# A change to a kernel

A Trainium2 kernel in raw Bass. Each change is traced through the code before it is run; then its result is given, and at the end why.

## The inputs

From the reference program:

~~~python
kernel_name = 'mk_seq_preln_d4_jaxref_r8_8ac91a'
~~~

The reference program's inputs, by name, type and shape:

~~~text
L0_attn_x: float32 [1, 2048, 128]
L0_attn_ln1_g: float32 [128]
L0_attn_ln1_b: float32 [128]
L0_attn_in_proj_w: float32 [128, 512]
L0_attn_conv_w: float32 [256, 1, 4]
L0_attn_conv_b: float32 [256]
L0_attn_x_proj_w: float32 [256, 40]
L0_attn_dt_proj_w: float32 [8, 256]
L0_attn_dt_proj_b: float32 [256]
L0_attn_A_log: float32 [256, 16]
L0_attn_D: float32 [256]
L0_attn_out_proj_w: float32 [256, 128]
L0_attn_ln2_g: float32 [128]
L0_attn_ln2_b: float32 [128]
L0_attn_ffn_w1: float32 [128, 512]
L0_attn_ffn_b1: float32 [512]
L0_attn_ffn_w2: float32 [512, 128]
L0_attn_ffn_b2: float32 [128]
L0_ffn_gate_w: float32 [128, 8]
L0_ffn_gate_b: float32 [8]
L0_ffn_w1: float32 [8, 128, 512]
L0_ffn_b1: float32 [8, 512]
L0_ffn_w2: float32 [8, 512, 128]
L0_ffn_b2: float32 [8, 128]
L1_attn_Wq: float32 [128, 128]
L1_attn_bq: float32 [128]
L1_attn_Wk: float32 [128, 128]
L1_attn_bk: float32 [128]
L1_attn_Wv: float32 [128, 128]
L1_attn_bv: float32 [128]
L1_attn_gamma: float32 [1]
L1_ffn_router_w: float32 [8, 128]
L1_ffn_w_gate: float32 [8, 128, 512]
L1_ffn_w_up: float32 [8, 128, 512]
L1_ffn_w_down: float32 [8, 512, 128]
L2_attn_Wq: float32 [128, 128]
L2_attn_bq: float32 [128]
L2_attn_Wk: float32 [128, 128]
L2_attn_bk: float32 [128]
L2_attn_Wv: float32 [128, 128]
L2_attn_bv: float32 [128]
L2_attn_Wo: float32 [128, 128]
L2_attn_bo: float32 [128]
L2_ffn_gate_w: float32 [128, 8]
L2_ffn_gate_b: float32 [8]
L2_ffn_w1: float32 [8, 128, 128]
L2_ffn_b1: float32 [8, 128]
L2_ffn_w2: float32 [8, 128, 128]
L2_ffn_b2: float32 [8, 128]
L2_ffn_w3: float32 [8, 128, 128]
L2_ffn_b3: float32 [8, 128]
L3_attn_w_qkv: float32 [128, 384]
L3_attn_w_o: float32 [128, 128]
L3_ffn_w1_w: float32 [512, 128]
L3_ffn_w1_s: float32 [512]
L3_ffn_w2_w: float32 [512, 128]
L3_ffn_w2_s: float32 [512]
L3_ffn_h1_w: float32 [512, 512]
L3_ffn_h1_s: float32 [512]
L3_ffn_h2_w: float32 [512, 512]
L3_ffn_h2_s: float32 [512]
L3_ffn_w3_w: float32 [128, 512]
L3_ffn_w3_s: float32 [128]
~~~

## The kernel

This version passes the check below. Parts that the changes do not touch are left out, as marked.

~~~python
from contextlib import ExitStack
import concourse.bass as bass
from concourse import mybir
F32 = mybir.dt.float32
BF16 = mybir.dt.bfloat16
U32 = mybir.dt.uint32
ALU = mybir.AluOpType
ACT = mybir.ActivationFunctionType
AX = mybir.AxisListType
ENGINE = mybir.EngineType
EVERY_ENGINE = [ENGINE.PE, ENGINE.Activation, ENGINE.Pool, ENGINE.DVE, ENGINE.SP]
P = 128
CT = 4
CW = CT * P
# ... lines 15 to 18 left out
class Core:
# ... lines 20 to 49 left out
    def sb(self, name, shape, dt=F32, ctx=None):
        return (ctx or self.ctx).enter_context(self.nc.sbuf_tensor(name, shape, dt))
    def sem(self, name):
        handle = self.nc.alloc_semaphore(name=name)
        self.part_sems.append(handle)
        return handle
# ... lines 56 to 62 left out
    def norm_vector(self, L, c):
# ... lines 64 to 77 left out
        for i in range(CT):
            last = v.tensor_scalar(self.xn[:, i, :], tile(i), self.meanvar[:, i, 0:1], self.rstd[:, i:i + 1],
                                   ALU.subtract, ALU.mult)
        last.then_inc(self.ln_xn, 1)
    def norm_pool(self, L):
        self.nc.gpsimd.wait_ge(self.ln_ve, L + 1)
        self.nc.gpsimd.tensor_tensor(self.rstd[:], self.veps[:], self.mhalf[:, 0:CT], ALU.pow)\
            .then_inc(self.ln_rs, 1)
    def norm_tensor(self, L):
        pe = self.nc.tensor
        pe.wait_ge(self.ln_xn, L + 1)
        if not isinstance(L, int) or L > 0:
            pe.wait_ge(self.ln_ev, L)
        for i in range(CT):
            last = pe.transpose(self.bank[7][:, i * P:(i + 1) * P], self.xn[:, i, :], self.ident[:])
        last.then_inc(self.ln_tr, 1)
    def norm_scalar(self, L, dst):
        self.nc.scalar.wait_ge(self.ln_tr, L + 1)
        self.nc.scalar.activation(dst, self.bank[7][:], ACT.Copy).then_inc(self.ln_ev, 1)
def constants(k):
    nc = k.nc
    loaded, zeroed, made = k.sem("x_loaded"), k.sem("const_zeroed"), k.sem("const_made")
    with nc.Block() as block:
        @block.sync
        def _(sp):
            sp.dma_start(k.X[:], k.t["x"].rearrange("(t p) d -> p t d", p=P)).then_inc(loaded, 16)
            sp.wait_ge(loaded, 16)
        @block.gpsimd
        def _(pool):
            nc.gpsimd.memset(k.ident[:], 0.0)
            nc.gpsimd.memset(k.ones[:], 1.0)
            nc.gpsimd.memset(k.mhalf[:], -0.5).then_inc(zeroed, 1)
            pool.wait_ge(zeroed, 1)
            nc.gpsimd.affine_select(out=k.ident[:], in_=k.ident[:], compare_op=ALU.not_equal, fill=1.0, base=0,
                                    pattern=[[-1, P]], channel_multiplier=1).then_inc(made, 1)
        @block.vector
        def _(dve):
            dve.wait_ge(made, 1)
            nc.vector.tensor_copy(k.identb[:], k.ident[:])
def mamba(k):
    nc, t, N, C = k.nc, k.t, k.N, k.C
    DI = t["in_proj_w"].shape[1] // 2
    H = DI // P
    NS = t["A_log"].shape[1]
    R = t["dt_proj_w"].shape[0]
    FB = t["ffn_w1"].shape[1] // P
    KC = t["conv_w"].shape[1]
    PAD = KC - 1
    L0 = k.L
    bank = k.bank
    tmp = ExitStack()
    sb = lambda name, shape, dt=F32: k.sb(name, shape, dt, tmp)
    with tmp:
        inw = sb("inw", [P, 2 * DI])
        g1 = sb("g1", [P, 1])
        b1 = sb("b1", [P, 1])
        g2 = sb("g2", [P, 1])
        b2 = sb("b2", [P, 1])
        cw = sb("cw", [P, H, KC])
        cb = sb("cb", [P, H])
        xpw = sb("xpw", [P, H, R + 2 * NS])
        xpw3 = sb("xpw3", [P, H, 3, 2 * NS])
        dtw = sb("dtw", [R, DI])
        dtb = sb("dtb", [P, H])
        A = sb("A", [P, H, NS])
        Dp = sb("Dp", [P, H])
        outw = sb("outw", [P, H, P])
        w1 = sb("m_w1", [P, FB * P])
        w1b = sb("m_w1b", [P, FB])
        w2 = sb("m_w2", [P, FB, P])
        w2b = sb("m_w2b", [1, P])
        xo = sb("xo", [P, k.T, P])
        xi = sb("xi", [P, H, PAD + N])
        sz = sb("sz", [P, H, N])
        xc = sb("xc", [P, H, N])
        dt = sb("dt", [P, H, N])
        dtx = sb("dtx", [P, H, N])
        BC3 = sb("BC3", [96, N], BF16)
        sel = sb("sel", [96, 2 * NS, P], BF16)
        rt1 = sb("rt1", [96, CW])
        rt2 = sb("rt2", [96, CW])
        hib = sb("hib", [96, CW], BF16)
        midb = sb("midb", [96, CW], BF16)
        lr = sb("lr", [R, CW])
        dBx = sb("dBx", [P, 2, H, CW])
# ... lines 163 to 168 stand in the diff
        s_r2 = k.sem("m_r2")
        s_ve2 = k.sem("m_ve2")
        s_xo = k.sem("m_xo")
        s_un = k.sem("m_un")
        s_in = k.sem("m_in")
        s_inev = k.sem("m_inev")
        s_cv = k.sem("m_conv")
        s_xc = k.sem("m_xc")
        s_xd = k.sem("m_xd")
        s_xde = k.sem("m_xde")
        s_bc = k.sem("m_bc")
        s_dtm = k.sem("m_dtm")
        s_dta = k.sem("m_dta")
        s_sp = k.sem("m_softplus")
        s_dt = k.sem("m_dt")
        s_dtx = k.sem("m_dtx")
        s_A = k.sem("m_A")
        wloads = [
            (inw[:], t["in_proj_w"]), (g1[:], t["ln1_g"].rearrange("(p o) -> p o", o=1)),
            (b1[:], t["ln1_b"].rearrange("(p o) -> p o", o=1)), (g2[:], t["ln2_g"].rearrange("(p o) -> p o", o=1)),
            (b2[:], t["ln2_b"].rearrange("(p o) -> p o", o=1)),
            (cw[:], t["conv_w"].rearrange("(h p) k -> p h k", p=P)),
            (cb[:], t["conv_b"].rearrange("(h p) -> p h", p=P)),
            (xpw[:], t["x_proj_w"].rearrange("(h p) k -> p h k", p=P)),
            (dtw[:], t["dt_proj_w"]), (dtb[:], t["dt_proj_b"].rearrange("(h p) -> p h", p=P)),
            (A[:], t["A_log"].rearrange("(h p) n -> p h n", p=P)), (Dp[:], t["D"].rearrange("(h p) -> p h", p=P)),
            (outw[:], t["out_proj_w"].rearrange("(h p) d -> p h d", p=P)),
            (w1[:], t["ffn_w1"]), (w1b[:], t["ffn_b1"].rearrange("(f p) -> p f", p=P)),
            (w2[:], t["ffn_w2"].rearrange("(f p) d -> p f d", p=P)),
            (w2b[:], t["ffn_b2"].rearrange("(o d) -> o d", o=1)),
        ]
        with nc.Block() as block:
            @block.sync
            def _(sp):
                with nc.allow_non_contiguous_dma(reason="small weights"):
                    for dst, src in wloads:
                        sp.dma_start(dst, src).then_inc(wl, 16)
            @block.gpsimd
            def _(pool):
                nc.gpsimd.memset(sel[:], 0.0)
                nc.gpsimd.memset(state[:], 0.0)
                nc.gpsimd.memset(xi[:, :, 0:PAD], 0.0).then_inc(sel0, 1)
                pool.wait_ge(sel0, 1)
                for part in range(3):
                    last = nc.gpsimd.affine_select(out=sel[:], in_=sel[:], compare_op=ALU.not_equal, fill=1.0,
                                                   base=-32 * part, pattern=[[-1, 2 * NS], [0, P]],
                                                   channel_multiplier=1)
                    last.then_inc(selm, 1)
                    pool.wait_ge(selm, part + 1)
                for c in range(C):
                    k.norm_pool(L0 + c)
                    pool.wait_ge(s_ve2, c + 1)
                    nc.gpsimd.tensor_tensor(r2[:], r2[:], k.mhalf[:, 0:CT], ALU.pow).then_inc(s_r2, 1)
            @block.vector
            def _(dve):
                dve.wait_ge(wl, 16 * len(wloads))
                for p in range(3):
                    last = nc.vector.tensor_copy(xpw3[:, :, p, :], xpw[:, :, R:R + 2 * NS])
                last.then_inc(s_A, 1)
                def norm(c):
                    L = L0 + c
                    v = nc.vector
                    tile = lambda i: k.X[:, c * CT + i, :]
                    for i in range(CT):
                        last = v.bn_stats(k.stats[:, i, :], tile(i))
                    last.then_inc(k.ln_st, 1)
                    v.wait_ge(k.ln_st, L + 1)
                    for i in range(CT):
                        last = v.bn_aggr(k.meanvar[:, i, :], k.stats[:, i, :])
                    last.then_inc(k.ln_mv, 1)
                    v.wait_ge(k.ln_mv, L + 1)
                    v.tensor_scalar(k.veps[:], k.meanvar[:, :, 1], EPS, None, ALU.add).then_inc(k.ln_ve, 1)
                    v.wait_ge(k.ln_rs, L + 1)
                    for i in range(CT):
                        last = v.tensor_scalar(xo[:, c * CT + i, :], tile(i), k.meanvar[:, i, 0:1],
                                               k.rstd[:, i:i + 1], ALU.subtract, ALU.mult)
                    last.then_inc(s_xo, 1)
                    v.tensor_tensor(r2[:], k.meanvar[:, :, 1], k.rstd[:], ALU.mult).then_inc(s_un, 1)
                    v.wait_ge(s_un, 3 * c + 1)
                    v.tensor_tensor(r2[:], r2[:], k.rstd[:], ALU.mult).then_inc(s_un, 1)
# ... lines 249 to 254 left out
                    for i in range(CT):
                        last = v.tensor_scalar(k.xn[:, i, :], xo[:, c * CT + i, :], r2[:, i:i + 1], None, ALU.mult)
                    last.then_inc(k.ln_xn, 1)
                    v.nop().then_inc(s_un, 1)
                def conv(c):
                    a = PAD + c * CW
                    for hh in range(H):
                        acc = xc[:, hh, c * CW:(c + 1) * CW]
                        dve.wait_ge(s_inev, 2 * H * c + hh + 1)
                        n0 = KC * (c * H + hh)
                        nc.vector.tensor_scalar(acc, xi[:, hh, a - PAD:a - PAD + CW], cw[:, hh, 0:1],
                                                cb[:, hh:hh + 1], ALU.mult, ALU.add).then_inc(s_cv, 1)
                        for j in range(1, KC):
                            dve.wait_ge(s_cv, n0 + j)
                            nc.vector.scalar_tensor_tensor(
                                out=acc, in0=xi[:, hh, a - PAD + j:a - PAD + j + CW], scalar=cw[:, hh, j:j + 1],
                                in1=acc, op0=ALU.mult, op1=ALU.add).then_inc(s_cv, 1)
# ... lines 272 to 297 left out
                for c in range(C):
                    cs = slice(c * CW, (c + 1) * CW)
                    dve.wait_ge(s_sp, 2)
                    nc.vector.tensor_tensor(dt[:, :, cs], dt[:, :, cs], dtx[:, :, cs], ALU.add).then_inc(s_dt, 1)
                    dve.wait_ge(s_dt, c + 1)
                    nc.vector.tensor_tensor(dtx[:, :, cs], dt[:, :, cs], xc[:, :, cs], ALU.mult)
            @block.tensor
            def _(pe):
                pe.wait_ge(wl, 16 * len(wloads))
                pe.wait_ge(s_A, 1)
                def branches(c):
                    k.norm_tensor(L0 + c)
                    pe.wait_ge(k.ln_ev, L0 + c + 1)
                    if c:
                        pe.wait_ge(s_inev, 2 * H * c)
                    for b in range(2 * H):
                        nc.tensor.matmul(bank[b][:], inw[:, b * P:(b + 1) * P], k.xnT[:, c * CW:(c + 1) * CW],
                                         start=True, stop=True).then_inc(s_in, 1)
                def b_c_rank(c):
                    cs = slice(c * CW, (c + 1) * CW)
                    pe.wait_ge(s_xc, c + 1)
                    if c:
                        pe.wait_ge(s_bc, 8 * c)
                    for hh in range(H):
                        last = nc.tensor.matmul(bank[4][0:96, :], xpw3[:, hh].rearrange("p a b -> p (a b)"),
                                                xc[:, hh, cs], start=(hh == 0), stop=(hh == H - 1))
                    last.then_inc(s_xd, 1)
                    for hh in range(H):
                        last = nc.tensor.matmul(bank[5][0:R, :], xpw[:, hh, 0:R], xc[:, hh, cs],
                                                start=(hh == 0), stop=(hh == H - 1))
                    last.then_inc(s_xd, 1)
                def steps_dt(c):
                    pe.wait_ge(s_bc, 8 * c + 8)
                    for hh in range(H):
                        if hh or c:
                            pe.wait_ge(s_dta, 2 * (c * H + hh))
                        nc.tensor.matmul(bank[6][:], dtw[:, hh * P:(hh + 1) * P], lr[:], start=True, stop=True)\
                            .then_inc(s_dtm, 1)
                branches(0)
                for c in range(C + 1):
                    if c + 1 < C:
                        branches(c + 1)
                    if c:
                        steps_dt(c - 1)
                    if c < C:
                        b_c_rank(c)
            @block.scalar
            def _(act):
                act.wait_ge(wl, 16 * len(wloads))
                act.wait_ge(sel0, 1)
                def take_branches(c):
                    cs = slice(c * CW, (c + 1) * CW)
                    act.wait_ge(k.ln_tr, L0 + c + 1)
                    nc.scalar.activation(k.xnT[:, cs], bank[7][:], ACT.Identity, bias=b1[:], scale=g1[:])\
                        .then_inc(k.ln_ev, 1)
                    for b in range(2 * H):
                        act.wait_ge(s_in, 2 * H * c + b + 1)
                        if b < H:
                            nc.scalar.activation(xi[:, b, PAD + c * CW:PAD + (c + 1) * CW], bank[b][:], ACT.Copy)\
                                .then_inc(s_inev, 1)
                        else:
                            nc.scalar.activation(sz[:, b - H, cs], bank[b][:], ACT.Silu).then_inc(s_inev, 1)
                def take_dt(c):
                    cs = slice(c * CW, (c + 1) * CW)
                    for hh in range(H):
                        act.wait_ge(s_dtm, c * H + hh + 1)
                        nc.scalar.activation(dt[:, hh, cs], bank[6][:], ACT.Relu, bias=dtb[:, hh:hh + 1])\
                            .then_inc(s_dta, 1)
                        nc.scalar.activation(dtx[:, hh, cs], bank[6][:], ACT.Abs, bias=dtb[:, hh:hh + 1])\
                            .then_inc(s_dta, 1)
                take_branches(0)
                for c in range(C + 1):
                    if c + 1 < C:
                        take_branches(c + 1)
                    if c:
                        take_dt(c - 1)
                    if c < C:
                        cs = slice(c * CW, (c + 1) * CW)
                        act.wait_ge(s_cv, KC * H * (c + 1))
                        nc.scalar.activation(xc[:, :, cs], xc[:, :, cs], ACT.Silu).then_inc(s_xc, 1)
                act.wait_ge(s_dta, 2 * H * C)
                nc.scalar.activation(dtx[:], dtx[:], ACT.Exp, scale=-1.0).then_inc(s_sp, 1)
                nc.scalar.activation(A[:], A[:], ACT.Exp).then_inc(s_A, 1)
                act.wait_ge(s_sp, 1)
                nc.scalar.activation(dtx[:], dtx[:], ACT.Ln, bias=1.0).then_inc(s_sp, 1)
                act.wait_ge(s_A, 2)
                nc.scalar.mul(A[:], A[:], -1.0)
        k.L += C
        q_b = k.sem("q_b")
        q_c = k.sem("q_c")
# ... lines 388 to 393 stand in the diff
        q_y = k.sem("q_y")
        q_yc = k.sem("q_yc")
        q_yg = k.sem("q_yg")
        yT = sb("yT", [P, H, CW])
        o_mm = k.sem("o_mm")
        o_x1 = k.sem("o_x1")
        x1 = xo
        assert H == 2
        U = C * NS
        cols = lambda c: slice(c * CW, (c + 1) * CW)
        decay_bank = lambda u, hh: bank[2 * (u % 2) + hh]
        sum_bank = lambda hh: bank[4 + hh]
        b_bank, c_bank = bank[6], bank[7]
        def wait(engine, sem, count):
            if count > 0:
                engine.wait_ge(sem, count)
        with nc.Block() as block:
            @block.tensor
            def _(pe):
# ... lines 413 to 418 stand in the diff
                        wait(pe, o_x1, c)
                    nc.tensor.matmul(c_bank[:], sel[:, NS + n, :], BC3[:, cols(c)], start=True, stop=True)\
                        .then_inc(q_c, 1)
                def y_sum(u):
                    c, n = divmod(u, NS)
                    if n == 0:
                        wait(pe, q_yc, H * c)
                    pe.wait_ge(q_hC, u + 1)
                    for hh in range(H):
                        last = nc.tensor.matmul(sum_bank(hh)[:], k.ident[:], hC[:, u % 2, hh, :],
                                                start=(n == 0), stop=(n == NS - 1))
                    last.then_inc(q_y, 1)
                def project(c):
                    pe.wait_ge(q_yg, c + 1)
                    pe.wait_ge(q_cs, (c + 1) * NS)
                    for i in range(CT):
                        for hh in range(H):
                            last = nc.tensor.matmul(c_bank[:, i * P:(i + 1) * P], yT[:, hh, i * P:(i + 1) * P],
                                                    outw[:, hh, :], start=(hh == 0), stop=(hh == H - 1))
                    last.then_inc(o_mm, 1)
                spread(0)
                for u in range(U):
                    c, n = divmod(u, NS)
                    if n < NS - 1:
                        spread(u + 1)
                    if n:
                        y_sum(u - 1)
                    if n == NS - 1:
                        y_sum(u)
                        project(c)
                        if c + 1 < C:
                            spread(u + 1)
            @block.scalar
            def _(act):
# ... lines 453 to 458 stand in the diff
                    for hh in range(H):
                        nc.scalar.activation(decay_bank(u, hh)[:], dt[:, hh, cols(c)], ACT.Exp,
                                             scale=A[:, hh, n:n + 1]).then_inc(q_dA, 1)
                    if u >= 2:
                        keep_state(u - 2)
# ... lines 464 to 469 stand in the diff
            def _(dve):
                v = nc.vector
                def gated(c):
                    dve.wait_ge(q_y, (c + 1) * NS)
                    for hh in range(H):
                        v.scalar_tensor_tensor(out=yT[:, hh, :], in0=xc[:, hh, cols(c)], scalar=Dp[:, hh:hh + 1],
                                               in1=sum_bank(hh)[:], op0=ALU.mult, op1=ALU.add).then_inc(q_yc, 1)
                    dve.wait_ge(q_yc, H * (c + 1))
                    v.tensor_tensor(yT[:], yT[:], sz[:, :, cols(c)], ALU.mult).then_inc(q_yg, 1)
                def residual(c):
# ... lines 480 to 503 stand in the diff
                    nc.gpsimd.tensor_tensor(hC[:, u % 2], h[:, u % 2], Cs[:, u % 2, None, :].to_broadcast([P, H, CW]),
                                            ALU.mult).then_inc(q_hC, 1)
        hT = [dtx[:].rearrange("p h n -> p (h n)")[:, b * FB * CW:(b + 1) * FB * CW].rearrange("p (f w) -> p f w", f=FB)
              for b in range(2)]
        f_x = k.sem("f_x")
        f_cp = k.sem("f_cp")
        f_h = k.sem("f_h")
        f_ev = k.sem("f_ev")
        f_y = k.sem("f_y")
        L1 = k.L
        with nc.Block() as block:
            @block.gpsimd
            def _(pool):
                for c in range(C):
                    k.norm_pool(L1 + c)
            @block.vector
            def _(dve):
                for c in range(C):
                    xt = k.X[:, c * CT:(c + 1) * CT, :]
                    nc.vector.tensor_tensor(xt, xt, x1[:, c * CT:(c + 1) * CT, :], ALU.add).then_inc(f_x, 1)
                keep, k.X = k.X, x1
                for c in range(C):
                    k.norm_vector(L1 + c, c)
                k.X = keep
                for c in range(C):
                    dve.wait_ge(f_x, c + 1)
                    dve.wait_ge(f_y, c + 1)
                    xt = k.X[:, c * CT:(c + 1) * CT, :]
                    nc.vector.tensor_tensor(xt, bank[4 + c % 2][:].rearrange("p (i d) -> p i d", i=CT), xt, ALU.add)\
                        .then_inc(f_cp, 1)
            @block.tensor
            def _(pe):
                for c in range(C):
                    k.norm_tensor(L1 + c)
                    pe.wait_ge(k.ln_ev, L1 + c + 1)
                    for f in range(FB):
                        if c:
                            pe.wait_ge(f_ev, (c - 1) * FB + f + 1)
                        nc.tensor.matmul(bank[f][:], w1[:, f * P:(f + 1) * P], k.xnT[:, c * CW:(c + 1) * CW],
                                         start=True, stop=True).then_inc(f_h, 1)
                    if c >= 2:
                        pe.wait_ge(f_cp, c - 1)
                    pe.wait_ge(f_ev, c * FB + FB)
                    for i in range(CT):
                        dst = bank[4 + c % 2][:, i * P:(i + 1) * P]
                        nc.tensor.matmul(dst, k.ones[0:1, :], w2b[:], start=True, stop=False)
                        for f in range(FB):
                            last = nc.tensor.matmul(dst, hT[c % 2][:, f, i * P:(i + 1) * P], w2[:, f, :],
                                                    start=False, stop=(f == FB - 1))
                    last.then_inc(f_y, 1)
            @block.scalar
            def _(act):
                for c in range(C):
                    act.wait_ge(k.ln_tr, L1 + c + 1)
                    nc.scalar.activation(k.xnT[:, c * CW:(c + 1) * CW], bank[7][:], ACT.Identity, bias=b2[:],
                                         scale=g2[:]).then_inc(k.ln_ev, 1)
                    for f in range(FB):
                        act.wait_ge(f_h, c * FB + f + 1)
                        if c >= 2:
                            act.wait_ge(f_y, c - 1)
                        nc.scalar.activation(hT[c % 2][:, f, :], bank[f][:], ACT.Gelu_apprx_tanh,
                                             bias=w1b[:, f:f + 1]).then_inc(f_ev, 1)
        k.L += C
def top_two(k, dve, act_sem, src, top, ti, tf, s):
    nc = k.nc
    for i in range(k.T):
        last = nc.vector.max(top[:, i, :], src[:, i, :])
    last.then_inc(s, 1)
    dve.wait_ge(s, act_sem + 1)
    for i in range(k.T):
        last = nc.vector.max_index(ti[:, i, :], top[:, i, :], src[:, i, :])
    last.then_inc(s, 1)
    dve.wait_ge(s, act_sem + 2)
    nc.vector.tensor_copy(tf[:], ti[:, :, 0:2]).then_inc(s, 1)
def experts(k, name, gated):
    nc, t, C, T, E = k.nc, k.t, k.C, k.T, k.E
    L0, bank, pre = k.L, k.bank, name
    FB = t[pre + "_w1"].shape[2] // P
    tmp = ExitStack()
    sb = lambda n, shape, dt=F32: k.sb(f"{name}_{n}", shape, dt, tmp)
    sem = lambda n: k.sem(f"{name}_{n}")
    with tmp:
        gw = sb("gw", [P, E])
        gb = sb("gb", [1, E])
        lg = sb("lg", [P, T, E])
# ... lines 589 to 610 left out
        with nc.Block() as block:
# ... lines 612 to 640 left out
            def _(dve):
# ... lines 642 to 653 left out
                nc.vector.tensor_tensor(wt[:, 1, :], ex[:], wt[:, 0, :], ALU.mult).then_inc(g_cb, 1)
                dve.wait_ge(g_cb, 5)
                dve.wait_ge(g_top, 3)
                for e in range(E):
                    if e:
                        dve.wait_ge(g_cb, 5 + 2 * e)
                    for j in range(2):
                        last = nc.vector.scalar_tensor_tensor(out=pick[:, j, :], in0=tf[:, :, j], scalar=float(e),
                                                              in1=wt[:, j, :], op0=ALU.is_equal, op1=ALU.mult)
# ... lines 663 to 666 left out
        with nc.Block() as block:
# ... lines 668 to 753 left out
            def _(dve):
# ... lines 755 to 757 left out
                def up(ep, u, c):
                    q = (ep * 2 + u) * C + c
                    for f in range(FB):
# ... lines 761 to 765 left out
                        nc.vector.tensor_tensor(hT[c % 2][:, f, :], bank[2 + f % 2][:], sg[:, f % 2, :], ALU.mult)\
                            .then_inc(s_hev, 1)
                def add(ep, u, c):
# ... lines 769 to 772 left out
                    for i in range(CT):
                        xt = k.X[:, c * CT + i, :]
                        last = nc.vector.scalar_tensor_tensor(
                            out=xt, in0=bank[4 + c % 2][:, i * P:(i + 1) * P],
                            scalar=comb[:, bass.ds(e, 1), c * CT + i], in1=xt, op0=ALU.mult, op1=ALU.add)
# ... lines 778 to 797 left out
def linear(k):
# ... lines 799 to 802 left out
    sb = lambda n, shape, dt=F32: k.sb("lin_" + n, shape, dt, tmp)
    sem = lambda n: k.sem("lin_" + n)
    with tmp:
# ... lines 806 to 812 left out
        Gn, tl, H, M = (sb(n, [P, P]) for n in ("Gn", "tl", "H", "M"))
# ... lines 814 to 816 left out
        with nc.Block() as block:
# ... lines 818 to 835 left out
            def _(act):
                for c in range(C):
                    k.norm_scalar(L0 + c, k.xnT[:, c * CW:(c + 1) * CW])
                    for i in range(c * CT, (c + 1) * CT):
# ... lines 840 to 842 left out
                        nc.scalar.activation(qk[:, i % 2, :], bank[i % 2][:, 0:2 * P], ACT.Copy).then_inc(s_ev, 1)
# ... lines 844 to 875 left out
            def _(dve):
# ... lines 877 to 885 left out
                v.tensor_scalar(diag[:], k.ident[:], nk[:, 1:2], None, ALU.mult).then_inc(s_row, 1)
# ... lines 887 to 889 left out
                v.scalar_tensor_tensor(out=Gn[:], in0=bank[2][:, 0:P], scalar=nk[:, 0:1], in1=sums[:, P:2 * P],
                                       op0=ALU.mult, op1=ALU.mult).then_inc(s_v, 1)
                dve.wait_ge(s_v, 3)
                v.scalar_tensor_tensor(out=tl[:], in0=sums[:, 0:P], scalar=EPSA, in1=sums[:, P:2 * P],
                                       op0=ALU.mult, op1=ALU.mult).then_inc(s_v, 1)
# ... lines 895 to 901 left out
                v.scalar_tensor_tensor(out=H[:], in0=Gn[:], scalar=1.0, in1=tl[:], op0=ALU.add, op1=ALU.mult)\
                    .then_inc(s_v, 1)
                dve.wait_ge(s_v, 7)
                v.tensor_scalar(H[:], H[:], gam[:], None, ALU.mult).then_inc(s_v, 1)
# ... lines 906 to 928 left out
def deep(k):
# ... lines 930 to 932 left out
    sb = lambda n, shape, dt=F32: k.sb("deep_" + n, shape, dt, tmp)
    sem = lambda n: k.sem("deep_" + n)
    with tmp:
# ... lines 936 to 952 left out
        with nc.Block() as block:
# ... lines 954 to 999 left out
            def _(dve):
# ... lines 1001 to 1008 left out
                v.tensor_scalar(lg[:], lg[:], sm[:], None, ALU.mult).then_inc(s_sm, 1)
# ... lines 1010 to 1014 left out
                for e in range(E):
                    if e:
                        dve.wait_ge(s_cb, 1 + e)
                    for j in range(2):
                        v.scalar_tensor_tensor(out=pick[:, j, :], in0=tf[:, :, j], scalar=float(e),
                                               in1=top[:, :, j], op0=ALU.is_equal, op1=ALU.mult)
# ... lines 1021 to 1032 left out
        with nc.Block() as block:
# ... lines 1034 to 1118 left out
            def _(dve):
                v = nc.vector
                for e in range(E):
                    for c in range(C):
# ... lines 1123 to 1127 left out
                        v.tensor_tensor(tiles(ry[c % 2]), tiles(bank[4 + c % 2]),
                                        r3[:, e, None, :].to_broadcast([P, CT, P]), ALU.add).then_inc(s_yb, 1)
                        dve.wait_ge(s_yb, q + 1)
                        for i in range(CT):
                            yt = ry[c % 2][:, i * P:(i + 1) * P]
                            last = v.tensor_scalar(yt, yt, 0.0, comb[:, e, c * CT + i:c * CT + i + 1], ALU.max, ALU.mult)
# ... lines 1134 to 1141 left out
def softmax_mixer(k, name, windowed):
# ... lines 1143 to 1154 left out
    sb = lambda n, shape, dt=F32: k.sb(f"{name}_{n}", shape, dt, tmp)
    sem = lambda n: k.sem(f"{name}_{n}")
    with tmp:
# ... lines 1158 to 1209 left out
        with nc.Block() as block:
# ... lines 1211 to 1215 left out
            def _(pool):
# ... lines 1217 to 1244 left out
                if not windowed:
# ... lines 1246 to 1250 left out
                    for i in range(2):
                        wide = lambda a: a[:, :, None].to_broadcast([P, HEADS, 1])
# ... lines 1253 to 1255 left out
            def _(dve):
# ... lines 1257 to 1262 left out
                if not windowed:
                    v.memset(norm2max[:], 0.0)
                    dve.wait_ge(lw, 16 * len(loads))
                    v.tensor_tensor(X0[:], k.X[:], bo[:, None, :].to_broadcast([P, T, P]), ALU.add)
                    v.tensor_scalar(bqkv[:, 0:P], bqkv[:, 0:P], SCALE, None, ALU.mult)
# ... lines 1268 to 1282 left out
            def _(act):
# ... lines 1284 to 1286 left out
                nc.scalar.activation(wqkv[:, 0:P], wqkv[:, 0:P], ACT.Copy, scale=SCALE)
        k.L += C
        def wait(engine, sem, count):
            if count > 0:
                engine.wait_ge(sem, count)
        inside = lambda y: 0 <= y < T
        FIRST = -5
        with nc.Block() as block:
            def qkv(pe, y):
                wait(pe, s_raw, y)
                wait(pe, s_qT, min(y - 1, T))
# ... lines 1298 to 1306 left out
            def turn_q(pe, y):
                wait(pe, s_raw, min(y + 2, T))
                turn(pe, y, qp, 6, s_tq)
            def turn_k(pe, y):
                wait(pe, s_q2, y - 2)
# ... lines 1312 to 1322 left out
            def first_pass(pe, y, g):
# ... lines 1324 to 1326 left out
                wait(pe, s_mx, y * G + (g - 1))
# ... lines 1328 to 1334 left out
            def second_pass(pe, y, g):
                if g == 0:
                    pe.wait_ge(s_q2, y + 1)
                wait(pe, s_ex, y * G + (g - 1))
# ... lines 1339 to 1346 left out
            def values(pe, y, m):
                if m == 0:
                    pe.wait_ge(s_V, y + 1)
                    wait(pe, s_osb, y)
# ... lines 1351 to 1359 left out
            def to_queries(pe, y):
                pe.wait_ge(s_osb, y + 1)
                wait(pe, s_x, y)
# ... lines 1363 to 1398 left out
            def take_raw(act, y):
                act.wait_ge(s_qkv, y + 1)
                wait(act, s_rot, 2 * (y - 2) + 1)
                nc.scalar.activation(raw[:, y % 2, :], bank[6][:, 0:3 * P], ACT.Copy).then_inc(s_raw, 1)
            def high_parts(act, y):
# ... lines 1404 to 1407 left out
                wait(act, s_tq, y - 1)
                wait(act, s_tk, y - 1)
                qk = qk_of(y)
                wide = lambda a: a[:, :, None, :].to_broadcast([P, HEADS, 3, HD])
                nc.scalar.activation(qp[y % 2][:, :, 2:5, :], wide(qk[:, 0]), ACT.Copy)
                nc.scalar.activation(kp[y % 2][:, :, 0:3, :], wide(qk[:, 1]), ACT.Copy).then_inc(s_hi, 1)
            def take_V(act, y):
                act.wait_ge(s_raw, y + 1)
                wait(act, s_pv, 4 * (y - RV + 2))
                nc.scalar.activation(V[:, y % RV, :, 0:HD], heads_of(raw[:, y % 2, 2 * P:3 * P]), ACT.Copy).then_inc(s_V, 1)
            def take_qT(act, y):
                act.wait_ge(s_tq, y + 1)
                wait(act, s_s, G * (y - 2))
                wait(act, s_q2, y - 2)
                nc.scalar.activation(qT[:, y % 3].rearrange("p g q -> p (g q)"), bf16_bank(6), ACT.Copy).then_inc(s_qT, 1)
            def take_kT(act, y, u):
                act.wait_ge(s_tk, y + 1)
                wait(act, s_t, G * (y - R + 2))
                rows = slice(64 * u, 64 * u + 64)
                nc.scalar.activation(kT[rows, y % R, :, u, :], bf16_bank(5)[rows, :].rearrange("p (g q) -> p g q", g=G),
                                     ACT.Copy).then_inc(s_kT, 1)
            def weights(act, y, w):
                n = y * G + w
                wait(act, s_pv, (n - 4) // 2 + 1)
# ... lines 1432 to 1449 left out
            def add_bias(dve, y):
                dve.wait_ge(s_qkv, y + 1)
                wait(dve, s_hi, y - 1)
                wait(dve, s_V, y - 1)
                wait(dve, s_sp, 4 * (y - 2) + 1)
                nc.vector.tensor_tensor(raw[:, y % 2, :], bank[6][:, 0:3 * P], bqkv[:], ALU.add).then_inc(s_raw, 1)
            def maximum(dve, y, g):
                dve.wait_ge(s_s, y * G + (g + 1))
                if g == 0:
                    wait(dve, s_mp, 5 * y)
                nc.vector.tensor_reduce(mx[:, 2 * g:2 * g + 2], bank[g % 2][:, 0:2 * HW].rearrange("p (j q) -> p j q", j=2),
                                        AX.X, ALU.max, negate=True).then_inc(s_mx, 1)
            def lengths(dve, y):
                v = nc.vector
                dve.wait_ge(s_raw, y + 1)
                v.tensor_tensor(square[:], qk_of(y), qk_of(y), ALU.mult).then_inc(s_nm, 1)
# ... lines 1466 to 1469 left out
            def split_maxima(dve, y):
                dve.wait_ge(s_mx, y * G + G)
                wait(dve, s_mt, y)
# ... lines 1473 to 1483 left out
            def maxima_onto_q(dve, y):
                dve.wait_ge(s_mt, y + 1)
                wait(dve, s_t, G * (y - 1))
                flat = lambda a: a.rearrange("p g q -> p (g q)")
                nc.vector.tensor_tensor(flat(q2[:, y % 2]), flat(qT[:, y % 3]), bf16_bank(5), ALU.add).then_inc(s_q2, 1)
            def take_values(dve, y):
                dve.wait_ge(s_pv, 4 * y + 4)
                wait(dve, s_t4, y)
                nc.vector.tensor_copy(osb[:].rearrange("p m q -> p (m q)"), bank[4][:]).then_inc(s_osb, 1)
            def normalise(dve, y):
                dve.wait_ge(s_t4, y + 1)
                wait(dve, s_t1, y)
                cols = bank[7][:].rearrange("p (h e) -> p h e", e=32)
                nc.vector.reciprocal(rec[:], cols[:, :, HD]).then_inc(s_rec, 1)
                dve.wait_ge(s_rec, y + 1)
                nc.vector.tensor_tensor(on[:], cols[:, :, 0:HD], rec[:, :, None].to_broadcast([P, HEADS, HD]), ALU.mult)\
                    .then_inc(s_on, 1)
            def take_features(dve, y):
                dve.wait_ge(s_t1, y + 1)
                wait(dve, s_pr, y)
# ... lines 1504 to 1531 left out
            def rotate(pool, y):
                pool.wait_ge(s_raw, y + 1)
                wait(pool, s_hi, y)
                pairs = raw[:, y % 2, 0:2 * P].rearrange("p (h d e) -> p h d e", d=HD // 2, e=2)
                for n, (x, a) in enumerate(((0, 0), (1, 1), (1, 0), (0, 1))):
                    f = cs[:, y, a, None, :].to_broadcast([P, 2 * HEADS, HD // 2])
                    last = nc.gpsimd.tensor_tensor(rot[:, n], pairs[:, :, :, x], f, ALU.mult)
# ... lines 1539 to 1551 left out
        if not windowed:
# ... lines 1553 to 1556 left out
            with nc.Block() as block:
                @block.vector
                def _(dve):
# ... lines 1560 to 1566 left out
                    v.tensor_tensor(both[:, 2:3], both[:, 0:1], both[:, 1:2], ALU.mult).then_inc(s_f, 1)
# ... lines 1568 to 1587 left out
def split_in_parts(k, pool, y, qk, qp, kp, left, s_sp, first=True):
# ... lines 1589 to 1591 left out
    wide = lambda a, n: a[:, :, None, :].to_broadcast([P, HEADS, n, HD])
# ... lines 1593 to 1608 left out
def all_keys(k, name, b, tmp):
# ... lines 1610 to 1613 left out
    sb = lambda n, shape, dt=F32: k.sb(f"{name}_all_{n}", shape, dt, tmp)
    sem = lambda n: k.sem(f"{name}_all_{n}")
# ... lines 1616 to 1628 left out
        sem(n) for n in ("bias", "xs", "qkv", "raw", "split", "kt", "qt", "ev", "ks", "s", "tile_max", "mx", "mp", "mt",
                         "q2", "kv", "t", "ex", "pv", "osb", "to_q", "rec", "on", "to_d", "onT", "proj", "x"))
    with nc.Block() as block:
# ... lines 1632 to 1646 left out
        def _(act):
            copy = lambda dst, src, **kw: nc.scalar.activation(dst, src, ACT.Copy, **kw)
# ... lines 1649 to 1681 left out
    with nc.Block() as block:
# ... lines 1683 to 1728 left out
        def _(act):
            copy = lambda dst, src: nc.scalar.activation(dst, src, ACT.Copy)
# ... lines 1731 to 1745 left out
        def _(dve):
# ... lines 1747 to 1750 left out
            with dve.Fori(0, T) as y:
# ... lines 1752 to 1765 left out
                v.tensor_scalar(mx[:], gm[:], -1.0, None, ALU.mult).then_inc(s_rec, 1)
# ... lines 1767 to 1781 left out
                cols = bank[7][:].rearrange("p (h e) -> p h e", e=32)
                v.reciprocal(b["rec"][:], cols[:, :, HD]).then_inc(s_rec, 1)
                dve.wait_ge(s_rec, 2 * y + 2)
                v.tensor_tensor(b["on"][:], cols[:, :, 0:HD], b["rec"][:, :, None].to_broadcast([P, HEADS, HD]),
                                ALU.mult).then_inc(s_on, 1)
# ... lines 1787 to 1791 left out
def ffn3(k):
# ... lines 1793 to 1797 left out
    sb = lambda n, shape, dt=F32: k.sb("f3_" + n, shape, dt, tmp)
    sem = lambda n: k.sem("f3_" + n)
    with tmp:
# ... lines 1801 to 1840 left out
        with nc.Block() as block:
# ... lines 1842 to 1894 left out
            def _(dve):
# ... lines 1896 to 1898 left out
                with dve.Fori(0, C // 2) as it:
                    for b in range(2):
                        for f in range(FB):
# ... lines 1902 to 1904 left out
                            v.scalar_tensor_tensor(out=hA[b][:, f, :], in0=bank[2 * (f % 2) + 1][:],
                                                   scalar=sc2[:, f:f + 1], in1=sg[:, f % 2, :], op0=ALU.mult,
                                                   op1=ALU.mult).then_inc(s_a, 1)
                    for b in range(2):
                        q = it * 2 + b
                        dve.wait_ge(s_y, q + 1)
                        v.tensor_tensor(ys[:], bank[b][:].rearrange("p (i d) -> p i d", i=CT),
                                        s3[:, None, :].to_broadcast([P, CT, P]), ALU.mult).then_inc(s_ys, 1)
# ... lines 1913 to 1996 left out
~~~

## The check

Each version is built for the chip and then run in the instruction-level simulator with its race detector on. The run must end, and the outputs must be finite and agree with the reference within bounds. A version can fail by a data race, a semaphore race, a deadlock, NaN or inf, wrong values, a read of memory that it has not written, or a refusal by the build. The simulator fills memory that was never written with NaN and refuses most reads of bytes that still belong to an earlier tile.

## Change 1, to the kernel above

~~~diff
--- before.py
+++ after.py
@@ -163,6 +163,7 @@
         h = sb("h", [P, 2, H, CW])
         hC = sb("hC", [P, 2, H, CW])
         Cs = sb("Cs", [P, 2, CW])
+        Bs = sb("Bs", [P, 2, CW])
         state = sb("state", [P, NS, H])
         r2 = sb("r2", [P, CT])
         wl, sel0, selm = k.sem("m_weights"), k.sem("m_sel_zeroed"), k.sem("m_sel_made")
@@ -388,6 +389,8 @@
         q_dA = k.sem("q_dA")
         q_cs = k.sem("q_cs")
         q_dBx = k.sem("q_dBx")
+        q_bs = k.sem("q_bs")
+        q_dBp = k.sem("q_dBp")
         q_h = k.sem("q_h")
         q_hC = k.sem("q_hC")
         q_st = k.sem("q_st")
@@ -413,6 +416,7 @@
                 def spread(u):
                     c, n = divmod(u, NS)
                     wait(pe, q_dBx, u)
+                    wait(pe, q_bs, u)
                     nc.tensor.matmul(b_bank[:], sel[:, n, :], BC3[:, cols(c)], start=True, stop=True).then_inc(q_b, 1)
                     wait(pe, q_cs, u)
                     if n == 0:
@@ -453,6 +457,11 @@
                 def keep_state(u):
                     act.wait_ge(q_h, H * (u + 1))
                     nc.scalar.activation(state[:, u % NS, :], h[:, u % 2, :, CW - 1], ACT.Copy).then_inc(q_st, 1)
+                def copy_b(u):
+                    act.wait_ge(q_dBx, u + 1)
+                    wait(act, q_dBp, u - 1)
+                    nc.scalar.activation(Bs[:, u % 2, :], b_bank[:], ACT.Copy).then_inc(q_bs, 1)
+                copy_b(0)
                 for u in range(U):
                     c, n = divmod(u, NS)
                     wait(act, q_h, H * (u - 1))
@@ -464,6 +473,8 @@
                     act.wait_ge(q_c, u + 1)
                     wait(act, q_hC, u - 1)
                     nc.scalar.activation(Cs[:, u % 2, :], c_bank[:], ACT.Copy).then_inc(q_cs, 1)
+                    if u + 1 < U:
+                        copy_b(u + 1)
                 for u in (U - 2, U - 1):
                     keep_state(u)
             @block.vector
@@ -480,24 +491,40 @@
                     dve.wait_ge(o_mm, c + 1)
                     xt = x1[:, c * CT:(c + 1) * CT, :]
                     v.tensor_tensor(xt, c_bank[:].rearrange("p (i d) -> p i d", i=CT), xt, ALU.add).then_inc(o_x1, 1)
+                def first_dBx(u):
+                    dve.wait_ge(q_b, u + 1)
+                    wait(dve, q_h, H * (u - 1))
+                    v.tensor_tensor(dBx[:, u % 2, 0], dtx[:, 0, cols(u // NS)], b_bank[:], ALU.mult).then_inc(q_dBx, 1)
+                first_dBx(0)
                 for u in range(U):
                     c, n = divmod(u, NS)
-                    dve.wait_ge(q_b, u + 1)
-                    v.tensor_tensor(dBx[:, u % 2], dtx[:, :, cols(c)], b_bank[:, None, :].to_broadcast([P, H, CW]),
-                                    ALU.mult).then_inc(q_dBx, 1)
+                    if u + 1 < U and n < NS - 1:
+                        first_dBx(u + 1)
                     dve.wait_ge(q_dBx, u + 1)
                     wait(dve, q_hC, u - 1)
                     wait(dve, q_st, max(u - 1, (u - NS + 1) if c else 0))
                     for hh in range(H):
                         dve.wait_ge(q_dA, H * u + hh + 1)
+                        if hh:
+                            dve.wait_ge(q_dBp, u + 1)
                         v.tensor_tensor_scan(h[:, u % 2, hh, :], decay_bank(u, hh)[:], dBx[:, u % 2, hh, :],
                                              state[:, n, hh:hh + 1], ALU.mult, ALU.add).then_inc(q_h, 1)
                     if n == NS - 1:
                         gated(c)
                         residual(c)
+                        if u + 1 < U:
+                            first_dBx(u + 1)
             @block.gpsimd
             def _(pool):
+                def other_dBx(u):
+                    pool.wait_ge(q_bs, u + 1)
+                    wait(pool, q_h, H * (u - 1))
+                    nc.gpsimd.tensor_tensor(dBx[:, u % 2, 1], dtx[:, 1, cols(u // NS)], Bs[:, u % 2, :], ALU.mult)\
+                        .then_inc(q_dBp, 1)
+                other_dBx(0)
                 for u in range(U):
+                    if u + 1 < U:
+                        other_dBx(u + 1)
                     pool.wait_ge(q_h, H * (u + 1))
                     pool.wait_ge(q_cs, u + 1)
                     wait(pool, q_y, u - 1)
~~~

### Trace

1. The diff by hunks.
 - Hunk 1 adds SBUF tensor `Bs` [P, 2, CW] fp32.
 - Hunk 2 adds semaphores `q_bs` and `q_dBp`.
 - Hunk 3 (PE) adds `wait(pe, q_bs, u)` before the matmul into `b_bank` = bank 6.
 - Hunk 4 (scalar) adds `copy_b(u)`, bank 6 to `Bs[:, u % 2]`, and a `copy_b(0)` before the loop.
 - Hunk 5 (scalar) adds `copy_b(u + 1)` at the end of trip u.
 - Hunk 6 (vector) replaces the full `dBx` product by `first_dBx`, half 0 only, one trip ahead except at `n == NS - 1`, where it follows `residual(c)`. The second scan waits on `q_dBp`.
 - Hunk 6 (pool) adds `other_dBx`, half 1 from `Bs`, one trip ahead, at the head of every trip.

2. Operands and space. `Bs` costs 2 * 512 * 4 = 4096 bytes per partition. The total cannot be formed, because N and the core's own tensors are in omitted lines. The Trainium skill's PSUM page says GpSimd cannot touch PSUM. `other_dBx` reads `dtx[:, 1, cols]` and `Bs`, both SBUF, and writes `dBx` in SBUF, so it is legal. The ScalarE read of bank 6 is legal, and its output is fp32 in SBUF. Shapes are [P, 512] on every side, and `assert H == 2` makes halves 0 and 1 the whole.

3. Bank 6 sharing. Could scalar and vector read it at once, or PE overwrite it? `first_dBx(u)` reads after `q_b >= u + 1` and increments `q_dBx`. `copy_b(u)` starts after `act.wait_ge(q_dBx, u + 1)`. `spread(u + 1)` waits for `q_dBx >= u + 1` and `q_bs >= u + 1`. For u = 0: matmul, q_b = 1, vector read, q_dBx = 1, scalar read, q_bs = 1, next matmul. The three accesses form a chain, so there is no collision.

4. Slot reuse of `Bs`. `copy_b(u)` overwrites slot u % 2, last read by `other_dBx(u - 2)`. It waits for `q_dBp >= u - 1`, which is the completion of products 0..u-2. For u = 2 that is q_dBp >= 1, product 0 done. The reuse is ordered.

5. Slot reuse of `dBx`. `first_dBx(u)` and `other_dBx(u)` both wait for `q_h >= H * (u - 1)`, all scans through u - 2, the last readers of the slot. The first scan of u reads half 0 after `dve.wait_ge(q_dBx, u + 1)`. The second reads half 1 after `dve.wait_ge(q_dBp, u + 1)`. Vector now has product u + 1 in flight when it waits for `q_dBx >= u + 1`; both increments come from one strict FIFO queue, so the first to arrive is that of product u. The read side is covered.

6. Progress on the first trips, with NS larger than 3.
 - Before the loops: vector issues `first_dBx(0)`, q_dBx = 1; scalar does `copy_b(0)`, q_bs = 1; pool does `other_dBx(0)`, q_dBp = 1.
 - Trip 0: PE runs `spread(1)`, giving q_b = 2. Vector runs `first_dBx(1)`, q_dBx = 2, then the scans once decays exist. Scalar writes decays 0, Cs 0, then `copy_b(1)`, q_bs = 2. Pool runs `other_dBx(1)`, then hC(0), q_hC = 1.
 - Middle trip u: pool waits for q_bs = u + 2, made by `copy_b(u + 1)` at the end of scalar's trip u. That needs `q_dBx >= u + 2`, issued by vector at the head of its trip u, which needs `q_b >= u + 2` from `spread(u + 1)` at the head of PE's trip u. None of these needs hC(u). PE's previous trip needs q_hC only to u - 1, and scalar needs only u - 1. Trips inside a chunk advance.

7. Does the lookahead also hold at the chunk boundary, u = NS - 1, c = 0? Vector's guard is `if u + 1 < U and n < NS - 1`, so it does not issue `first_dBx(NS)` at the trip's head; that comes after `gated(0)` and `residual(0)`. PE likewise issues `spread(NS)` only after `y_sum(NS - 1)` and `project(0)`. Pool's guard is only `if u + 1 < U`, so it calls `other_dBx(NS)` at the head of trip NS - 1, before hC(NS - 1).

8. Following the waits there:
 - Pool stands at `pool.wait_ge(q_bs, NS + 1)`, with hC(NS - 1) behind it, so q_hC stays at NS - 1.
 - The increment to q_bs = NS + 1 is `copy_b(NS)` on scalar, which waits for `q_dBx >= NS + 1`.
 - That increment is `first_dBx(NS)` on vector, behind `gated(0)`, which waits for `q_y >= NS`.
 - q_y reaches NS at `y_sum(NS - 1)` on PE, which waits for `q_hC >= NS`.
 - q_hC reaches NS only by pool's hC(NS - 1), queued after the wait of the first item.
 The cycle is pool, scalar, vector, PE, pool. Each engine's queue is in order and no other printed line increments these semaphores. Vector's second item is doubly blocked, since `q_b >= NS + 1` needs `spread(NS)` behind the same `y_sum`.

9. Is there a second chunk at all? With C = 1, U = NS and the guard `u + 1 < U` would skip the call. The later block of the same function takes `hT` as two slices of `dtx`, each FB * 512 columns, from H * N = 2N columns, so N must be at least FB * 512. `ffn3` loops `dve.Fori(0, C // 2)` over pairs of chunks, and C = 1 gives no pair. So C is at least 2 and the boundary is reached.

10. Remaining places. At c = 0 the state wait `max(u - 1, ...)` is unchanged, and `keep_state` follows the decays as before. The added pool lookahead touches no memory that the scans of u - 1 still hold, by its q_h wait. No race or unwritten read turns up before the boundary.

11. Forecast: data ordering is sound through the first chunk, but at u = NS - 1 four engines wait on one another in a ring on every schedule. No earlier fault was found, so a hang is expected, at the first boundary between chunks.

Verdict before the run: it deadlocks (chance of passing: 2 in 100).

### Result

The version deadlocked.

~~~text
DeadlockException: Deadlock detected!
simulate(): machine quiescent with 17 timeline(s) still parked — deadlock:
  Core 0: PL waits for ACT, ACT waits for DVE, DVE waits for PE, PE waits for PL.
  The program has branches, so an instruction said to be still to come may never run.
  Core 0: PL is stuck at I-2676 (EventSemaphore, just before kernel.py:522): q_bs (Sem137) is 16 and must be >= 17. ACT I-1311 (Activation, kernel.py:463) would add 1, but comes 1 instruction after I-1310, where ACT is stuck; 47 more instructions would add to it.
  Core 0: ACT is stuck at I-1310 (EventSemaphore, just before kernel.py:463): q_dBx (Sem136) is 16 and must be >= 17. DVE I-2022 (TensorTensor, kernel.py:497) would add 1, but comes 5 instructions after I-2014, where DVE is stuck; 47 more instructions would add to it.
  Core 0: DVE is stuck at I-2014 (TensorScalarPtr, kernel.py:486): q_y (S
~~~

## Trying a fix

Steps 7 and 8 found this ring. PL's `q_bs` 16, needing 17, is `other_dBx(NS)` with NS = 16; ACT's `q_dBx` 16, needing 17, is `copy_b(NS)`; DVE's `q_y` line, cut off, sits at `gated(0)`. Pool needs the boundary exception that vector has.

~~~diff
--- before.py
+++ after.py
@@ -524,5 +524,5 @@
                 other_dBx(0)
                 for u in range(U):
-                    if u + 1 < U:
+                    if u + 1 < U and u % NS < NS - 1:
                         other_dBx(u + 1)
                     pool.wait_ge(q_h, H * (u + 1))
@@ -531,4 +531,6 @@
                     nc.gpsimd.tensor_tensor(hC[:, u % 2], h[:, u % 2], Cs[:, u % 2, None, :].to_broadcast([P, H, CW]),
                                             ALU.mult).then_inc(q_hC, 1)
+                    if u + 1 < U and u % NS == NS - 1:
+                        other_dBx(u + 1)
         hT = [dtx[:].rearrange("p h n -> p (h n)")[:, b * FB * CW:(b + 1) * FB * CW].rearrange("p (f w) -> p f w", f=FB)
               for b in range(2)]
~~~

At a boundary hC(NS - 1) now precedes the wait for `q_bs`, so `y_sum`, `gated`, `project`, `residual`, `spread(NS)`, `first_dBx(NS)` and `copy_b(NS)` follow in turn. Every product is still issued once and in order, so the `q_dBp` counts and slot waits hold, and no space is added. The remaining risk is a race after the first chunk that the hang concealed; the recounted waits show none. Chance of passing: 93 in 100.

The patched version passed the check.

The run confirms that the boundary order ends without a hang or a reported race; the patched version was not run on a chip. The patch cures the fault and gives up only a lookahead that could never complete, since `first_dBx(NS)` itself needs hC(NS - 1). The forecast's "follow in turn" is too strict: the first matmul of `spread(NS)` does not wait for `residual`; only its second waits, on `o_x1`. The printed lines show no other place to mend.

## Why change 1 failed

The deciding rule comes from the code: a wait blocks every later instruction of its engine, and the count it needs depends on one of them. Before the change, pool's waits in trip u were on scans, `Cs` copies and older sums, none of which needs hC(u). A chip would hang too (not run), since the ring of waits does not depend on timing and the Trainium skill's page on hangs names an unsatisfiable set of waits as a usual cause.

The trace in hindsight. The forecast was right. Steps 7 and 8 decided it, and their counts hold with NS = 16, as the message implies.

Step 9 inferred C >= 2 from `ffn3`, because the definition of C is left out. The message settles it: 16 increments done, one named and 47 more give U = 64, so C = 4. The data ordering argued in steps 3 to 5 is not contradicted, and the patched version keeps those lines apart from where pool makes its boundary call.

To carry over. When work is issued one trip ahead on several engines, compare the lookahead guards of all of them at the chunk boundary. If one engine's producer is held back there, a consumer that waits for it ahead of its own pending product closes a ring when the held-back work depends on that product.
